# GRU layer, expert mixture with low-rank adapters, then a tanh recurrence

A Trainium2 kernel in raw Bass, and a series of changes to it. Each change is traced through the code, then its result is given.

The kernel works through 128 time steps in 16 chunks of eight steps, 256 columns a chunk, with the chunks offset so that the first recurrence, the expert layer, the adapter and the second recurrence run on different chunks at once. The tensor queue writes the matrix products into PSUM banks such as `ps_rh`, `ps_z`, `ps_a`, `ps_b`, `ps_c` and `ps_n`; the scalar queue applies tanh and Gelu, the vector queue does the gating and sums, Pool adds the final two terms for all but the last step, and SP moves chunks in and out. In each iteration the work of other chunks is fitted into `slot_a` and `slot_b` of the eight recurrence steps. After the loops, hand-written tails on the queues finish the last chunks, partly in halves. Explicit semaphores order everything across engines, most raised once per chunk, half or step and awaited by count.

## The inputs

The reference program's inputs, by name, type and shape:

~~~text
x: float32 [32, 128, 128]
cond_1024: float32 [32, 128]
L0_cond_W_z: float32 [128, 128]
L0_cond_U_z: float32 [128, 128]
L0_cond_C_z: float32 [128, 128]
L0_cond_b_z: float32 [128]
L0_cond_W_r: float32 [128, 128]
L0_cond_U_r: float32 [128, 128]
L0_cond_C_r: float32 [128, 128]
L0_cond_b_r: float32 [128]
L0_cond_W: float32 [128, 128]
L0_cond_U: float32 [128, 128]
L0_cond_C: float32 [128, 128]
L0_cond_b: float32 [128]
L1_cond_router_w: float32 [8, 128]
L1_cond_router_t_w: float32 [8, 128]
L1_cond_router_bias: float32 [8]
L1_cond_sw1: float32 [256, 128]
L1_cond_sw3: float32 [256, 128]
L1_cond_sw2: float32 [128, 256]
L1_cond_rw1: float32 [8, 64, 128]
L1_cond_rw2: float32 [8, 128, 64]
L2_cond_base_up: float32 [128, 128]
L2_cond_base_down: float32 [128, 128]
L2_cond_ln_gamma: float32 [128]
L2_cond_ln_beta: float32 [128]
L2_cond_W1: float32 [128, 128]
L2_cond_bias1: float32 [128]
L2_cond_W2: float32 [128, 4096]
L2_cond_bias2: float32 [4096]
L3_cond_Wx: float32 [128, 128]
L3_cond_Wh: float32 [128, 128]
L3_cond_b: float32 [128]
~~~

## The kernel

This version passes the check below. Parts that the changes do not touch are left out, as marked.

~~~python
import concourse.bass as bass
from concourse import mybir
from contextlib import ExitStack
B, T, D = 32, 128, 128
NE, HR, HS = 8, 64, 256
R = 8
ST = 8
NC = T // ST
CB = ST * B
GB = 16
ROUTER_EPS = 1e-9
LN_EPS = 1e-5
EULER = 2.718281828459045
V_R, V_Z, V_H, V_T, V_B, V_END = 0, 128, 256, 384, 392, 520
G_COND = 0
G_C = 96
G_W = G_C + 392
G_U = G_W + 384
G_END = G_U + 384
M_SW1, M_SW3, M_RW1, M_SW2, M_RW2, M_RT, M_RB = 0, 256, 512, 1024, 1280, 1792, 1800
M_END = M_RB + 16
A_DOWN, A_UP, A_W1, A_GAMMA, A_BETA, A_BIAS1, A_BIAS2, A_WX, A_WH = 0, 128, 256, 384, 385, 386, 387, 419, 547
A_END = A_WH + 128
K_ID, K_HOT, K_MASK, K_LT = 0, 128, 128 + CB, 128 + CB + GB
K_END = K_LT + NE * NE
A1, B1, A2, B2 = range(4)
def recurrent_stack_kernel(nc, x_t, gru_pack, add_rows, cond_nat, moe_pack, ada_pack, w2_pack, const_pack, out_t):
    f32, bf16, f32r = mybir.dt.float32, mybir.dt.bfloat16, mybir.dt.float32r
    ALU, ACT, AX = mybir.AluOpType, mybir.ActivationFunctionType, mybir.AxisListType
    ctx = ExitStack()
    with ctx:
        def sb(name, shape, dt=f32):
            return ctx.enter_context(nc.sbuf_tensor(name, shape, dt))
        def bank(name):
            return ctx.enter_context(nc.psum_tensor(name, [128, 512], f32))
        def sem(name):
            return ctx.enter_context(nc.semaphore(name))
# ... lines 38 to 100 left out
        LN_VAR, LN_OUT = 6, 7
# ... lines 102 to 126 left out
        def cols(s, n=1):
            return slice(s * B, (s + n) * B)
# ... lines 129 to 134 left out
        def wide(a):
            return a.unsqueeze(2).broadcast_to([128, 2, NE])
        MOE_BANKS, RNN_BANKS = (ps_a, ps_z[1]), (ps_n, ps_a)
        def has(c, lag):
            return not isinstance(c, int) or 0 <= c - lag < NC
        FIRST_LOOP, LAST_LOOP = 5, 14
        LAST = NC - 1
        HALF = (slice(0, CB // 2), slice(CB // 2, CB))
        HG = CB // 4
        ADAPTER_MM = (0, 0, 0, 0, 2, 3, 2, 2, 2, 3, 2, 4, 2, 4, 2, 4)
        EVACUATE = ((0, 4, 0), (0, 6, 0), (0, 7, 0), (1, 0, 0))
        WARM_START, WARM_SPLIT, WARM = 16, 22, ((4, 5), (0, 3), (1, 2))
        GATE_STEPS, OTHER = 17, 13
        RNN_EARLY = 3
# ... lines 149 to 157 left out
        def need(eng, semaphore, count):
            if not isinstance(count, int) or count > 0:
                eng.wait_ge(semaphore, count)
# ... lines 161 to 164 left out
        def _(sp):
            sp.dma_start(gru[:, 0:G_W], gru_pack[:, 0:G_W]).then_inc(s_cond_w, 16)
            sp.dma_start(xin[0][:, :], x_t[:, 0:CB]).then_inc(x_loaded[0], 16)
            sp.dma_start(gru[:, G_W:G_END], gru_pack[:, G_W:G_END]).then_inc(s_gru, 16)
            sp.dma_start(xin[1][:, :], x_t[:, CB:2 * CB]).then_inc(x_loaded[1], 16)
            sp.dma_start(rnn[1][:, cols(ST - 1)], gru_pack[:, 0:B]).then_inc(s_h30, 16)
            sp.dma_start(ada[:, :], ada_pack).then_inc(s_ada, 16)
            for m in range(4):
                sp.dma_start(w2[:, m], w2_pack[:, m]).then_inc(s_w2[m], 16)
            sp.dma_start(moe[:, :], moe_pack).then_inc(s_moe, 16)
            def iteration(h, p):
                c = 2 * h + p
                if has(c, -1) and not (isinstance(c, int) and c == 0):
                    sp.wait_ge(x0_ready, c)
                    sp.dma_start(xin[1 - p][:, :], x_t[:, bass.ds(c * CB + CB, CB)]).then_inc(x_loaded[1 - p], 16)
                if has(c, 3):
                    sp.wait_ge(y_ready, c - 2)
                    sp.dma_start(out_t[:, bass.ds((c - 3) * CB, CB)], yout[1 - p][:, :]).then_inc(y_stored[1 - p], 16)
            run_iterations(iteration, sp)
            iteration(NC // 2, 0)
            iteration(NC // 2, 1)
            for count_of, steps in ((y_ready, slice(0, CB - B)), (y_last, slice(CB - B, CB))):
                sp.wait_ge(count_of, NC if count_of is y_ready else 1)
                sp.dma_start(out_t[:, LAST * CB + steps.start:LAST * CB + steps.stop],
                             yout[1][:, steps]).then_inc(y_stored[1], 16)
            sp.wait_ge(y_stored[0], 16 * (NC // 2))
            sp.wait_ge(y_stored[1], 16 * (NC // 2 + 1))
        @block.gpsimd
        def _(pool):
# ... lines 194 to 213 left out
            def iteration(h, p):
# ... lines 215 to 225 left out
                if has(c, 3):
# ... lines 227 to 229 left out
                    pool.tensor_tensor(yout[1 - p][:, :], x2[1 - p][:, :], rnn[1 - p][:, :],
                                       ALU.add).then_inc(y_ready, 1)
            run_iterations(iteration, pool)
            iteration(NC // 2, 0)
            iteration(NC // 2, 1)
            pool.wait_ge(x2_half, 2)
            pool.wait_ge(n_ready, T - 1)
            pool.wait_ge(y_stored[1], 16 * (NC // 2 - 1))
            pool.tensor_tensor(yout[1][:, 0:CB - B], x2[1][:, 0:CB - B], rnn[1][:, 0:CB - B],
                               ALU.add).then_inc(y_ready, 1)
        @block.tensor
        def _(pe):
            mm = nc.tensor.matmul
            def keep_warm(n, bank_of_zeros=ps_n):
                for _ in range(n):
                    mm(bank_of_zeros[:, 0:256], filler[:, 0:128], filler[:, :], start=True, stop=True)
# ... lines 246 to 252 left out
            pe.wait_ge(s_const, 16)
            nc.tensor.transpose(ps_c[:, 0:B], lnbuf[:, 3, :], ident[0:B, 0:B]).then_inc(ln_tp, 1)
            keep_warm(WARM_SPLIT // 2)
            def high_product(out, w, s_hi, first):
                mm(out, w, s_hi, start=first, stop=False, skip_group_check=True)
            def high_products(out, w_hi, w_lo, s_hi, first):
                high_product(out, w_hi, s_hi, first)
                high_product(out, w_lo, s_hi, False)
            def low_product(out, w_hi, s_lo):
                return mm(out, w_hi, s_lo, start=False, stop=True, skip_group_check=True)
            def per_batch_terms(out, v, first):
                mm(out, vparts[:, v:v + 128], hot[:, :], start=first, stop=False, skip_group_check=True)
            def project_low(out, n):
                low_product(out, gate_hi[:, n * 128:(n + 1) * 128], x_lo[:, :])
            def gate_u(n):
                return u_scaled[:, n * 128:(n + 1) * 128]
            def project_r_terms(p):
                per_batch_terms(ps_rh[1 - p][:, 0:CB], V_R, True)
            def project_r(c, p):
                pe.wait_ge(x_hi_ready, c + 2)
                per_batch_terms(ps_rh[1 - p][:, CB:2 * CB], V_H, False)
                high_products(ps_rh[1 - p][:, 0:CB], gate_hi[:, 0:D], gate_lo[:, 0:D], x_hi[:, :], False)
            def project_h(p):
                w = slice(2 * D, 3 * D)
                high_products(ps_rh[1 - p][:, CB:2 * CB], gate_hi[:, w], gate_lo[:, w], x_hi[:, :], False)
            def project_rh_low(c, p):
                pe.wait_ge(x_lo_ready, c + 2)
                project_low(ps_rh[1 - p][:, 0:CB], 0)
                project_low(ps_rh[1 - p][:, CB:2 * CB], 2)
            def project_z(p, pieces):
                out, w = ps_z[1 - p][:, 0:CB], slice(D, 2 * D)
                for piece in pieces:
                    if piece == 0:
                        per_batch_terms(out, V_Z, True)
                    if piece == 1:
                        high_product(out, gate_hi[:, w], x_hi[:, :], False)
                    if piece == 2:
                        high_product(out, gate_lo[:, w], x_hi[:, :], False)
                    if piece == 3:
                        project_low(out, 1)
            def adapter_mm(part_rank):
# ... lines 294 to 302 left out
                if r == R - 1:
                    last.then_inc(w_mm, 1)
            def setup(c, s, slot):
                if c < 2:
                    keep_warm(WARM[c if c or s < 2 else 2][slot])
                if (c, s, slot) == (0, 0, 1):
                    pe.wait_ge(c_ready, 1)
                    mm(ps_c[:, 0:B], ada[:, A_W1:A_W1 + D], adah[:, 0, :], start=True, stop=True).then_inc(h2_mm, 1)
                if c == 0:
                    first = sum(ADAPTER_MM[:2 * s + slot])
                    for part_rank in range(first, first + ADAPTER_MM[2 * s + slot]):
                        adapter_mm(part_rank)
                if (c, s, slot) == (1, 1, 0):
                    pe.wait_ge(w_out, 4)
                    for k, m in enumerate((A1, B2)):
                        for g in range(2):
                            last = nc.tensor.transpose(ps_a[:, (2 * k + g) * 128:(2 * k + g + 1) * 128],
                                                       adapt[:, m, g * GB:(g + 1) * GB, :], ident)
                    last.then_inc(t_mm, 1)
# ... lines 322 to 331 left out
            def u_product():
                low_rank(A2, x1, u_mm)
            def v_product():
                low_rank(B1, mid, v_product_mm)
            def add_low_rank(c, masked, k, done):
                pe.wait_ge(masked, c - 1)
                for g in range(2):
                    last = mm(group(ps_a[:, 0:CB], g), adapt_t[:, k, g, :], proj[:, g], start=False, stop=True,
                              skip_group_check=True)
                last.then_inc(done, 1)
            def up_product_of_mid(c):
                pe.wait_ge(mid_ready, c - 1)
                mm(ps_a[:, 0:CB], ada[:, A_UP:A_UP + D], mid[:, :], start=True, stop=False, skip_group_check=True)
            def router(c, p):
# ... lines 346 to 349 left out
                for k in range(2):
# ... lines 351 to 353 left out
                    last = mm(ps_b[:, k * NE:(k + 1) * NE], hot[:, tile], vparts[:, V_T:V_T + NE],
                              start=False, stop=True)
                last.then_inc(router_mm, 1)
            def up_high(out, part, k):
                w = slice(k * 128, (k + 1) * 128)
                high_products(out[:, part * CB:(part + 1) * CB], up_hi[:, w], up_lo[:, w], x0_hi[:, :], part == 0)
            def up_low(out, part, k):
                return low_product(out[:, part * CB:(part + 1) * CB], up_hi[:, k * 128:(k + 1) * 128], x0_lo[:, :])
            def gates_by_row(half):
                out, wide = (ps_c, ps_b)[half], gates_wide[half]
                for k in range(2):
                    for tile in range(2):
                        last = nc.tensor.transpose(
                            out[:, k * CB + tile * 128:k * CB + (tile + 1) * 128],
                            wide[:, tile, 2 * k:2 * k + 2, :], ident)
                last.then_inc(gate_tp, 1)
            def moe_down(k, half, banks=(ps_a, ps_a)):
                col, src = (M_SW2 + k * 128, shared[:, k]) if k < 2 else (M_RW2 + (k - 2) * 128, hid[:, k - 2])
                part = slice(half * 128, (half + 1) * 128)
                first = k == 0 and (half == 0 or banks[0] is not banks[1])
                return mm(banks[half][:, part], moe[:, col:col + 128], src[:, part], start=first,
                          stop=(k == 5), skip_group_check=True)
            def slot_a(h, p, c, s):
                if isinstance(c, int):
                    setup(c, s, 0)
                if has(c, -1):
                    if s == 2:
                        project_r_terms(p)
                    if s == 5:
                        project_z(p, (0, 1, 2))
                    if s == 6 and not has(c, 1):
                        project_z(p, (3,))
                if has(c, 2):
                    if s == 0:
                        moe_down(5, 1).then_inc(moe_mm, 1)
                    if s == 1:
                        u_product()
                    if s == 3:
                        v_product()
                if has(c, 1):
                    if s == 0:
                        router(c, p)
                    if s == 1:
                        pe.wait_ge(x0_lo_ready, c)
                        up_low(ps_c, 0, 0)
                    if s == 2:
                        up_low(ps_b, 0, 2)
                        up_high(ps_b, 1, 3)
                        up_low(ps_b, 1, 3).then_inc(sw3_mm, 1)
                    if s == 3:
                        pe.wait_ge(sa_ready, c)
                        high_product(ps_c[:, 0:CB], up_hi[:, 4 * D:5 * D], x0_hi[:, :], True)
                    if s == 4:
                        pe.wait_ge(shared_ready, c)
                        up_high(ps_b, 0, 6)
                        up_high(ps_b, 1, 7)
                        up_low(ps_b, 0, 6)
                    if s == 5:
                        need(pe, x2_ready, c - 1)
                        moe_down(0, 0)
                    if s == 6:
                        pe.wait_ge(wide_ready, 2 * c - 1)
                        pe.wait_ge(gelu_ready, 2 * c - 1)
                        gates_by_row(0)
                        if has(c, -1):
                            project_z(p, (3,))
                    if s == 7:
                        pe.wait_ge(hid_ready, 2 * c - 1)
                        moe_down(2, 0)
                        moe_down(2, 1)
                        moe_down(3, 0)
            def rnn_step(q, k, step, out=ps_n):
                before = rnn[q][:, cols(k - 1)] if k else rnn[1 - q][:, cols(ST - 1)]
                need(pe, n_ready, step)
                if isinstance(step, int) and step == 0:
                    pe.wait_ge(s_h30, 16)
                mm(out[:, cols(k)], ada[:, A_WH:A_WH + D], before, start=False, stop=True,
                   skip_group_check=True).then_inc(n_mm, 1)
            def rnn_input(q, part, out=ps_n):
                mm(out[:, part], vparts[:, V_B:V_END], hot[:, part], start=True, stop=False,
                   skip_group_check=True)
                mm(out[:, part], ada[:, A_WX:A_WX + D], x2[q][:, part], start=False, stop=True,
                   skip_group_check=True)
            def second_recurrence(c, p, s):
                if s == ST - RNN_EARLY and has(c, 2):
                    pe.wait_ge(x2_ready, c - 1)
                    need(pe, n_ready, c * ST - 2 * ST)
                    rnn_input(p, slice(0, CB))
                if has(c, 3 if s < ST - RNN_EARLY else 2):
                    k = (s + RNN_EARLY) % ST
                    q = p if s >= ST - RNN_EARLY else 1 - p
                    rnn_step(q, k, RNN_STEP(c, s))
            def slot_b(h, p, c, s):
# ... lines 447 to 450 left out
                if has(c, 1):
                    if s == 0:
                        if isinstance(c, int) and c == 1:
                            pe.wait_ge(up_lo_ready, 2)
                        pe.wait_ge(x0_hi_ready, c)
                        up_high(ps_c, 0, 0)
                        up_high(ps_c, 1, 1)
                    if s == 1:
                        up_low(ps_c, 1, 1).then_inc(sw1_mm, 1)
                        pe.wait_ge(neg_ready, c)
                        up_high(ps_b, 0, 2)
                    if s == 3:
                        high_product(ps_c[:, 0:CB], up_lo[:, 4 * D:5 * D], x0_hi[:, :], False)
                        up_high(ps_c, 1, 5)
                        up_low(ps_c, 0, 4)
                        up_low(ps_c, 1, 5).then_inc(rw1_mm, 1)
                    if s == 4:
                        up_low(ps_b, 1, 7).then_inc(rw1_mm, 1)
                    if s == 5:
                        moe_down(0, 1)
                    if s == 6:
                        moe_down(1, 0)
                        moe_down(1, 1)
                        pe.wait_ge(wide_ready, 2 * c)
                        pe.wait_ge(gelu_ready, 2 * c)
                        gates_by_row(1)
                    if s == 7:
                        moe_down(3, 1)
                        pe.wait_ge(hid_ready, 2 * c)
                        moe_down(4, 0)
                        moe_down(4, 1)
# ... lines 482 to 490 left out
                        add_low_rank(c, vm_ready, 0, ada_mm)
                if has(c, -1):
                    if s == 2:
                        project_r(c, p)
                    if s == 3:
                        project_h(p)
                    if s == 4:
                        project_rh_low(c, p)
                if s == ST - RNN_EARLY:
                    second_recurrence(c, p, s)
            pe.wait_ge(v_ready, 2)
            pe.wait_ge(s_hot, 1)
            pe.wait_ge(gate_lo_ready, 1)
            project_r_terms(1)
            project_r(-1, 1)
            project_h(1)
            project_rh_low(-1, 1)
            project_z(1, range(4))
            def iteration(h, p):
                c = 2 * h + p
# ... lines 511 to 528 left out
            def step(chunk, k):
                out = RNN_BANKS[k * 2 // ST] if chunk == LAST else ps_n
                rnn_step(chunk % 2, k, chunk * ST + k, out)
            c = NC
            moe_down(5, 1).then_inc(moe_mm, 1)
            router(c, 0)
            step(LAST - 2, 3)
            pe.wait_ge(x0_hi_ready, c)
            up_high(ps_c, 0, 0)
            up_high(ps_c, 1, 1)
            down_product(c)
            u_product()
            pe.wait_ge(x0_lo_ready, c)
            up_low(ps_c, 0, 0)
            up_low(ps_c, 1, 1).then_inc(sw1_mm, 1)
            pe.wait_ge(neg_ready, c)
            up_high(ps_b, 0, 2)
            up_high(ps_b, 1, 3)
            up_low(ps_b, 0, 2)
            up_low(ps_b, 1, 3).then_inc(sw3_mm, 1)
            step(LAST - 2, 4)
            add_low_rank(c, um_ready, 1, pre_mm)
# ... lines 551 to 554 left out
            for half, read_out in enumerate((sa_ready, shared_ready)):
# ... lines 556 to 559 left out
                up_low(out, 0, k)
                up_low(out, 1, k + 1).then_inc(rw1_mm, 1)
                if half == 0:
                    step(LAST - 2, 7)
            add_low_rank(c, vm_ready, 0, ada_mm)
            pe.wait_ge(x2_ready, c - 1)
            pe.wait_ge(n_ready, LAST * ST - ST)
            rnn_input(0, slice(0, CB))
            step(LAST - 1, 0)
            for k in range(2):
                for half in range(2):
                    moe_down(k, half, MOE_BANKS)
            step(LAST - 1, 1)
            for half in range(2):
                pe.wait_ge(wide_ready, 2 * c - 1 + half)
                pe.wait_ge(gelu_ready, 2 * c - 1 + half)
                gates_by_row(half)
            step(LAST - 1, 2)
            for half in range(2):
                for k in range(2, 6):
                    if half == 0 and k in (2, 4, 5):
                        pe.wait_ge(hid_ready, 2 * c - 1 + (2, 4, 5).index(k))
                    last = moe_down(k, half, MOE_BANKS)
                last.then_inc(moe_half, 1)
                step(LAST - 1, 3 + half)
            def low_rank_half(h, part, src, ready, done):
                pe.wait_ge(ready, h + 1)
                for g in range(2):
                    last = mm((ps_b, ps_c)[h][:, g * HG:(g + 1) * HG], adapt[:, part, g * GB:(g + 1) * GB, :],
                              group(src[:, HALF[h]], g), start=(g == 0), stop=True, skip_group_check=True)
                last.then_inc(done, 1)
            def add_half(h, base, k, masked_half, done):
                pe.wait_ge(masked_half, h + 1)
                for g in range(2):
                    last = mm(group(base[h][:, 0:CB // 2], g), adapt_t[:, k, g, :],
                              proj[:, g, h * ST // 2:(h + 1) * ST // 2], start=False, stop=True,
                              skip_group_check=True)
                last.then_inc(done, 1)
            def u_half(h):
                low_rank_half(h, A2, x1, x1_half, u_mm_half)
                mm(ps_rh[h][:, 0:CB // 2], ada[:, A_DOWN:A_DOWN + D], x1[:, HALF[h]], start=True, stop=False,
                   skip_group_check=True)
            def v_half(h):
                low_rank_half(h, B1, mid, mid_half, v_mm_half)
                mm(ps_z[h][:, 0:CB // 2], ada[:, A_UP:A_UP + D], mid[:, HALF[h]], start=True, stop=False,
                   skip_group_check=True)
            u_half(0)
            step(LAST - 1, 5)
            u_half(1)
            add_half(0, ps_rh, 1, um_half, pre_half)
            step(LAST - 1, 6)
            add_half(1, ps_rh, 1, um_half, pre_half)
            step(LAST - 1, 7)
            v_half(0)
            v_half(1)
            add_half(0, ps_z, 0, vm_half, ada_half)
            add_half(1, ps_z, 0, vm_half, ada_half)
            pe.wait_ge(n_ready, LAST * ST)
            pe.wait_ge(x2_half, 1)
            rnn_input(1, HALF[0])
            step(LAST, 0)
            pe.wait_ge(x2_half, 2)
            rnn_input(1, HALF[1], RNN_BANKS[1])
            for k in range(1, ST):
                step(LAST, k)
                if k < ST - 1:
                    keep_warm(4, ps_rh[0])
        @block.scalar
        def _(act):
            act.dma_start(cond[:, :], cond_nat).then_inc(s_cond, 16)
            act.dma_start(rows[:, :], add_rows).then_inc(s_rows, 16)
            act.dma_start(const[:, :], const_pack).then_inc(s_const, 16)
            fn = nc.scalar.activation
# ... lines 633 to 642 left out
            def high_x0(c, p):
                act.wait_ge(x0_ready, c)
                fn(x0_hi[:, :], x0[1 - p][:, :], ACT.Copy).then_inc(x0_hi_ready, 1)
            def gelu_mid(c):
                act.wait_ge(pre_mm, c - 1)
                fn(mid[:, :], ps_a[:, 0:CB], ACT.Gelu).then_inc(mid_ready, 1)
            def tanh_w1(c):
                act.wait_ge(sw1_mm, c)
                fn(shared[:, :, :], ps_c[:, :].rearrange("p (k n) -> p k n", k=2),
                   ACT.Tanh, scale=0.5).then_inc(sig_ready, 1)
            def gelu_hidden(c, half):
                act.wait_ge(rw1_mm, 2 * c - 1 + half)
                fn(hid[:, 2 * half:2 * half + 2, :], (ps_c, ps_b)[half][:, :].rearrange(
                    "p (k n) -> p k n", k=2), ACT.Gelu).then_inc(gelu_ready, 1)
# ... lines 657 to 674 left out
            def widen(c, half):
                act.wait_ge(gates_ready, c)
                fn(gates_wide[half][:, :, :, :], gates[:, :, 4 * half:4 * half + 4].unsqueeze(3).broadcast_to(
                    [128, 2, NE // 2, HR]), ACT.Copy).then_inc(wide_ready, 1)
            def slot_b(h, c, p, s):
                if has(c, 1):
                    if s == 1:
                        tanh_w1(c)
                    if s in (3, 4):
                        gelu_hidden(c, s - 3)
                    if s == 5:
                        widen(c, 0)
                if s == 1 and has(c, 0) and has(c, -1):
                    act.wait_ge(x_loaded[1 - p], 16 * of_parity(h, p, -1))
                    fn(x_hi[:, :], xin[1 - p][:, :], ACT.Copy).then_inc(x_hi_ready, 1)
# ... lines 690 to 692 left out
            def iteration(h, p):
                c = 2 * h + p
                for s in range(ST):
                    if has(c, 0):
                        act.wait_ge(r_mm, c * ST + s + 1)
                        fn(rgate[:, :], ps_rh[p][:, cols(s)], ACT.Tanh, scale=0.5).then_inc(r_ready, 1)
                        act.wait_ge(z_mm, c * ST + s + 1)
                        fn(zgate[:, :], ps_z[p][:, cols(s)], ACT.Tanh, scale=0.5).then_inc(z_ready, 1)
                    slot_a(c, p, s)
                    if has(c, 0):
                        act.wait_ge(c_mm, c * ST + s + 1)
                        fn(cand[:, :], ps_rh[p][:, CB + s * B:CB + (s + 1) * B], ACT.Tanh).then_inc(cand_ready, 1)
                    if s == ST - RNN_EARLY:
                        slot_b(h, c, p, s)
# ... lines 707 to 715 left out
            def step(chunk, k):
                rnn_tanh(chunk % 2, k, chunk * ST + k, RNN_BANKS[k * 2 // ST] if chunk == LAST else ps_n)
            def gelu_mid_half(h):
                act.wait_ge(pre_half, h + 1)
                fn(mid[:, HALF[h]], ps_rh[h][:, 0:CB // 2], ACT.Gelu).then_inc(mid_half, 1)
            c = NC
            high_x0(c, 0)
# ... lines 723 to 728 left out
            gelu_hidden(c, 0)
            step(LAST - 2, 7)
            gelu_hidden(c, 1)
            step(LAST - 1, 0)
            widen(c, 0)
            widen(c, 1)
            for k in range(1, 6):
                step(LAST - 1, k)
            gelu_mid_half(0)
            step(LAST - 1, 6)
            gelu_mid_half(1)
            step(LAST - 1, 7)
            act.wait_ge(y_ready, NC - 2)
            for k in range(ST):
                step(LAST, k)
        @block.vector
        def _(dve):
            v = nc.vector
# ... lines 747 to 766 left out
            assert ln_count[0] == LN_OUT
            def split_terms(part, steps):
                for n in steps:
                    if n == 0:
# ... lines 771 to 773 left out
                    if n == 2:
                        v.tensor_copy(vtop[:, part], vres[:, part]).then_inc(v_mid_ready, 1)
                        dve.wait_ge(v_mid_ready, 1 if part.start == 0 else 2)
                        v.tensor_tensor(vparts[64:96, part], vres[64:96, part], vtop[64:96, part],
                                        ALU.subtract).then_inc(v_ready, 1)
            dve.wait_ge(s_rows, 16)
            dve.wait_ge(v_mm, 1)
# ... lines 781 to 786 left out
            def setup(c, s, slot):
                if c == 0 and s in (0, 1) and slot:
                    split_terms(slice(V_T, V_END), ((0, 1), (2,))[s])
                if c == 0 and s in (5, 6) and slot:
                    part = slice((s - 5) * 512, (s - 4) * 512)
                    dve.wait_ge(up_hi_ready, s - 4)
                    v.tensor_tensor(up_lo[:, part], moe[:, part], up_hi[:, part].bitcast(f32),
                                    ALU.subtract).then_inc(up_lo_ready, 1)
                if (c, s, slot) in EVACUATE:
                    m = EVACUATE.index((c, s, slot))
                    dve.wait_ge(w_mm, m + 1)
                    out = adapt[:, m].rearrange("p b r -> p r b")
                    bias = ada[:, A_BIAS2 + m * R:A_BIAS2 + (m + 1) * R].unsqueeze(2).broadcast_to([128, R, B])
                    v.tensor_tensor(out, (ps_a, ps_b, ps_c, ps_a)[m][:, 0:CB].rearrange("p (r b) -> p r b", b=B),
                                    bias, ALU.add).then_inc(w_out, 1)
                if (c, s, slot) == (1, 1, 0):
                    dve.wait_ge(t_mm, 1)
                    v.tensor_copy(adapt_t[:, :, :, :].rearrange("p k g n -> p (k g n)"), ps_a[:, :]).then_inc(t_out, 1)
            def masked(c, done, out_sem):
                dve.wait_ge(done, c - 1)
                v.tensor_tensor(proj[:, :, :, :].rearrange("p g t b -> p (g t) b"),
                                ps_a[:, CB:2 * CB].rearrange("p (n b) -> p n b", b=GB),
                                mask.unsqueeze(1).broadcast_to([128, 2 * ST, GB]), ALU.mult).then_inc(out_sem, 1)
            def gate_steps(c, steps):
                done = (c - 1) * (GATE_STEPS - 1)
                def after(n):
                    dve.wait_ge(gate_chain, done + n + 1)
                for n in steps:
                    if n == 0:
                        dve.wait_ge(sum_ready, c)
                        ins = v.reciprocal(score, expneg[:, 1, :].rearrange("p (k e) -> p k e", k=2))
                    if n == 1:
                        after(0)
                        ins = v.tensor_tensor(biased, score, moe[:, M_RB:M_RB + 2 * NE].rearrange(
                            "p (k e) -> p k e", k=2), ALU.add)
                    if n == 2:
                        after(1)
                        ins = v.tensor_tensor(at_least, by_j, by_e, ALU.is_ge)
                    if n == 3:
                        ins = v.tensor_tensor(above, by_j, by_e, ALU.is_gt)
                    if n == 4:
                        after(2)
                        ins = v.tensor_tensor(at_least, at_least, lt.unsqueeze(1).broadcast_to([128, 2, NE, NE]),
                                              ALU.mult)
                    if n == 5:
                        after(4)
                        ins = v.tensor_tensor(beats, above, at_least, ALU.max)
                    if n == 6:
                        after(5)
                        ins = v.reduce_sum(rank, beats, axis=AX.X)
                    if n == 7:
                        after(6)
                        ins = v.tensor_scalar(chosen, rank, 2.0, None, ALU.is_lt)
                    if n == 8:
                        after(7)
                        ins = v.tensor_tensor(picked, chosen, score, ALU.mult)
                    if n == 9:
                        after(8)
                        ins = v.reduce_sum(den, picked, axis=AX.X)
                    if n == 10:
                        after(9)
                        ins = v.tensor_scalar(ok, den, ROUTER_EPS, 2.0, ALU.is_gt, ALU.mult)
                    if n == 11:
                        ins = v.tensor_scalar(den_eps, den, ROUTER_EPS, None, ALU.add)
                    if n == 12:
                        after(11)
                        ins = v.reciprocal(rden, den_eps)
                    if n == 13:
                        ins = v.tensor_scalar(other, ok, -0.5, 1.0, ALU.mult, ALU.add)
                    if n == 14:
                        after(12)
                        ins = v.tensor_tensor(scale, ok, rden, ALU.mult)
                    if n == 15:
                        after(14)
                        ins = v.tensor_tensor(scaled_gates, picked, wide(scale), ALU.mult)
                    if n == 16:
                        after(15)
                        dve.wait_ge(even_ready, c)
                        v.tensor_tensor(gates[:, :, :], scaled_gates, even_gates, ALU.add).then_inc(gates_ready, 1)
                    else:
                        ins.then_inc(gate_chain, 1)
            def flat(t):
                return t.rearrange("p k n -> p (k n)")
            def gate_half(c, half):
                dve.wait_ge(gate_tp, 2 * c - 1 + half)
                part = flat(hid[:, 2 * half:2 * half + 2, :])
                v.tensor_tensor(part, part, (ps_c, ps_b)[half][:, :], ALU.mult).then_inc(hid_ready, 1)
            def negate_logits(c):
                dve.wait_ge(router_mm, c)
                v.tensor_scalar(neglog[:, :], ps_b[:, 0:2 * NE], -1.0, None, ALU.mult).then_inc(neg_ready, 1)
            def low_x0(c, p):
                dve.wait_ge(x0_hi_ready, c)
                v.tensor_tensor(x0_lo[:, :], x0[1 - p][:, :], x0_hi[:, :].bitcast(f32),
                                ALU.subtract).then_inc(x0_lo_ready, 1)
            def silu_w1(c):
                dve.wait_ge(sig_ready, c)
                v.scalar_tensor_tensor(flat(shared[:, :, :]), flat(shared[:, :, :]), 1.0, ps_c[:, :],
                                       ALU.add, ALU.mult).then_inc(sa_ready, 1)
            def times_w3(c):
                dve.wait_ge(sw3_mm, c)
                dve.wait_ge(sa_ready, c)
                v.tensor_tensor(flat(shared[:, :, :]), flat(shared[:, :, :]), ps_b[:, :],
                                ALU.mult).then_inc(shared_ready, 1)
            def make_x1(part, p, src, done, count, ready):
                dve.wait_ge(done, count)
                v.scalar_tensor_tensor(x1[:, part], src[:, part], 1.0 / 6.0, x0[p][:, part], ALU.mult,
                                       ALU.add).then_inc(ready, 1)
            def make_x2(c, p):
                dve.wait_ge(ada_mm, c - 1)
                need(dve, y_ready, c - 3)
                v.scalar_tensor_tensor(x2[p][:, :], x1[:, :], 2.0, ps_a[:, 0:CB], ALU.mult,
                                       ALU.add).then_inc(x2_ready, 1)
            def slot_a(c, p, s):
                if isinstance(c, int):
                    setup(c, s, 0)
                if has(c, 2):
                    if s == 0:
                        make_x1(slice(0, CB), p, ps_a, moe_mm, c - 1, x1_ready)
                    if s == 1:
                        masked(c, u_mm, um_ready)
                if has(c, 1):
                    if s == 0:
                        negate_logits(c)
                    if s == 2:
                        gate_steps(c, range(0, 3))
                    if s == 3:
                        times_w3(c)
                    if s == 4:
                        gate_steps(c, range(6, 9))
                    if s == 5:
                        gate_steps(c, range(12, GATE_STEPS))
                    if s == 6:
                        dve.wait_ge(gelu_ready, 2 * c - 1)
                        gate_half(c, 0)
            def slot_b(c, p, s):
                if isinstance(c, int):
                    setup(c, s, 1)
                if has(c, 2):
                    if s == 3:
                        masked(c, v_product_mm, vm_ready)
                    if s == 4:
                        make_x2(c, p)
                if has(c, 1):
                    if s == 0:
                        low_x0(c, p)
                    if s == 2:
                        silu_w1(c)
                        gate_steps(c, range(3, 4))
                    if s == 3:
                        gate_steps(c, range(4, 6))
                    if s == 4:
                        gate_steps(c, range(9, 12))
                    if s == 6:
                        gate_half(c, 1)
                if s == ST - 1 and has(c, 0):
                    dve.wait_ge(h_ready, c * ST + ST)
                    v.scalar_tensor_tensor(x0[p][:, :], hist[p][:, :], 0.5, xin[p][:, :], ALU.mult,
                                           ALU.add).then_inc(x0_ready, 1)
            def iteration(h, p):
                c = 2 * h + p
                for s in range(ST):
                    g = c * ST + s
                    before = hist[p][:, cols(s - 1)] if s else hist[1 - p][:, cols(ST - 1)]
                    if has(c, 0):
                        dve.wait_ge(r_ready, g + 1)
                        v.scalar_tensor_tensor(rh[:, :], rgate[:, :], 1.0, before, ALU.add,
                                               ALU.mult).then_inc(rh_ready, 1)
                        dve.wait_ge(z_ready, g + 1)
                        v.scalar_tensor_tensor(keep[:, :], zgate[:, :], 1.0, before, ALU.subtract,
                                               ALU.mult).then_inc(keep_ready, 1)
                    slot_a(c, p, s)
                    if has(c, 0):
                        dve.wait_ge(keep_ready, g + 1)
                        dve.wait_ge(cand_ready, g + 1)
                        v.scalar_tensor_tensor(take[:, :], zgate[:, :], 1.0, cand[:, :], ALU.add,
                                               ALU.mult).then_inc(take_ready, 1)
                        dve.wait_ge(take_ready, g + 1)
                        v.scalar_tensor_tensor(hist[p][:, cols(s)], keep[:, :], -0.5, take[:, :], ALU.mult,
                                               ALU.add).then_inc(h_ready, 1)
                    slot_b(c, p, s)
            run_iterations(iteration, dve)
            c = NC
            make_x1(slice(0, CB), 0, ps_a, moe_mm, c - 1, x1_ready)
            negate_logits(c)
            low_x0(c, 0)
            masked(c, u_mm, um_ready)
            silu_w1(c)
            times_w3(c)
            gate_steps(c, range(0, 4))
            masked(c, v_product_mm, vm_ready)
            gate_steps(c, range(4, 10))
            make_x2(c, 0)
            gate_steps(c, range(10, GATE_STEPS))
            gate_half(c, 0)
            dve.wait_ge(gate_tp, 2 * c)
            for k in range(2):
                v.tensor_tensor(hid[:, 2 + k, :], hid[:, 2 + k, :], ps_b[:, k * CB:(k + 1) * CB],
                                ALU.mult).then_inc(hid_ready, 1)
            for h in range(2):
                make_x1(HALF[h], 1, MOE_BANKS[h], moe_half, h + 1, x1_half)
            def masked_half(h, done, ready):
                dve.wait_ge(done, h + 1)
                v.tensor_tensor(proj[:, :, h * ST // 2:(h + 1) * ST // 2, :],
                                (ps_b, ps_c)[h][:, 0:2 * HG].rearrange("p (g t b) -> p g t b", g=2, b=GB),
                                mask.unsqueeze(1).unsqueeze(1).broadcast_to([128, 2, ST // 2, GB]),
                                ALU.mult).then_inc(ready, 1)
            for h in range(2):
                masked_half(h, u_mm_half, um_half)
            for h in range(2):
                masked_half(h, v_mm_half, vm_half)
            for h in range(2):
                dve.wait_ge(ada_half, h + 1)
                dve.wait_ge(y_ready, NC - 2)
                v.scalar_tensor_tensor(x2[1][:, HALF[h]], x1[:, HALF[h]], 2.0, ps_z[h][:, 0:CB // 2], ALU.mult,
                                       ALU.add).then_inc(x2_half, 1)
            dve.wait_ge(y_stored[1], 16 * (NC // 2 - 1))
            dve.wait_ge(n_ready, T)
            dve.wait_ge(x2_half, 2)
            v.tensor_tensor(yout[1][:, CB - B:CB], x2[1][:, CB - B:CB], rnn[1][:, CB - B:CB],
                            ALU.add).then_inc(y_last, 1)
_INPUTS = ["x_t", "gru_pack", "add_rows", "cond_nat", "moe_pack", "ada_pack", "w2_pack", "const_pack"]
def kernel(**inputs):
    import numpy as np
    import concourse.bacc as bacc
    from concourse import mybir as mb
    from concourse.bass_utils import run_bass_kernel_spmd
# ... lines 1013 to 1022 left out
    moe_pack = np.concatenate(
        [n(1, "sw1").T, n(1, "sw3").T, n(1, "rw1").reshape(NE * HR, D).T,
         n(1, "sw2").T.reshape(2, 128, D).transpose(1, 0, 2).reshape(128, 2 * D),
         n(1, "rw2").transpose(0, 2, 1).reshape(NE // 2, 2 * HR, D).transpose(1, 0, 2).reshape(128, NE // 2 * D),
         n(1, "router_w").T, np.broadcast_to(np.tile(n(1, "router_bias"), 2), (128, 2 * NE))], axis=1)
# ... lines 1028 to 1033 left out
    for part in range(3):
        hot[part * B:(part + 1) * B] = np.tile(np.eye(B, dtype=f32), (1, ST))
# ... lines 1036 to 1042 left out
    for name in _INPUTS:
        v = np.ascontiguousarray(values[name])
        arrays[name + "_dram"] = v
        args.append(nc.dram_tensor(name + "_dram", v.shape, mb.dt.from_np(v.dtype), kind="ExternalInput").ap())
    args.append(nc.dram_tensor("out_dram", (D, T * B), mb.dt.float32, kind="ExternalOutput").ap())
# ... lines 1048 to 1051 left out
~~~

## The check

Each version is built for the chip and then run in the instruction-level simulator with its race detector on. The run must end, and the outputs must be finite and agree with the reference within bounds. A version can fail by a data race (a PSUM bank conflict among them), a semaphore race, a deadlock, NaN or inf, wrong values, a read of memory that it has not written, or a refusal by the build. The simulator fills memory that was never written with NaN and refuses most reads of bytes that still belong to an earlier tile.

## Change 1, to the kernel above

~~~diff
--- before.py
+++ after.py
@@ -574,14 +574,18 @@
                 pe.wait_ge(wide_ready, 2 * c - 1 + half)
                 pe.wait_ge(gelu_ready, 2 * c - 1 + half)
                 gates_by_row(half)
+            step(LAST - 1, 1)
+            pe.wait_ge(hid_ready, 2 * c - 1)
+            for half in range(2):
+                moe_down(2, half, MOE_BANKS)
+                moe_down(3, half, MOE_BANKS)
             step(LAST - 1, 2)
-            for half in range(2):
-                for k in range(2, 6):
-                    if half == 0 and k in (2, 4, 5):
-                        pe.wait_ge(hid_ready, 2 * c - 1 + (2, 4, 5).index(k))
-                    last = moe_down(k, half, MOE_BANKS)
-                last.then_inc(moe_half, 1)
-                step(LAST - 1, 3 + half)
+            pe.wait_ge(hid_ready, 2 * c)
+            moe_down(4, 0, MOE_BANKS)
+            moe_down(4, 1, MOE_BANKS)
+            pe.wait_ge(hid_ready, 2 * c + 1)
+            moe_down(5, 0, MOE_BANKS).then_inc(moe_half, 1)
+            moe_down(5, 1, MOE_BANKS).then_inc(moe_half, 1)
             def low_rank_half(h, part, src, ready, done):
                 pe.wait_ge(ready, h + 1)
                 for g in range(2):
@@ -604,16 +608,18 @@
                 mm(ps_z[h][:, 0:CB // 2], ada[:, A_UP:A_UP + D], mid[:, HALF[h]], start=True, stop=False,
                    skip_group_check=True)
             u_half(0)
-            step(LAST - 1, 5)
+            step(LAST - 1, 3)
             u_half(1)
             add_half(0, ps_rh, 1, um_half, pre_half)
-            step(LAST - 1, 6)
+            step(LAST - 1, 4)
             add_half(1, ps_rh, 1, um_half, pre_half)
-            step(LAST - 1, 7)
             v_half(0)
+            step(LAST - 1, 5)
             v_half(1)
             add_half(0, ps_z, 0, vm_half, ada_half)
+            step(LAST - 1, 6)
             add_half(1, ps_z, 0, vm_half, ada_half)
+            step(LAST - 1, 7)
             pe.wait_ge(n_ready, LAST * ST)
             pe.wait_ge(x2_half, 1)
             rnn_input(1, HALF[0])
~~~

The change reorders the tensor queue's tail, so that the last `moe_down` calls run half by half per `k` and the `step(LAST - 1, k)` calls sit at new places. Two things are to be checked: whether each `step(LAST - 1, k)` adds its product to `ps_n` and raises `n_mm` exactly once, and whether `v_half` and those steps are ordered compatibly with the scalar queue's `gelu_mid_half`.

The line `step(LAST - 1, 1)` ahead of the `gates_by_row` loop is outside the diff and stays; the diff adds a second one behind that loop. Both run `rnn_step` for step 14 * 8 + 1 = 113 on `ps_n`, columns 32:64. The first raises `n_mm` to 114, which supplies the scalar queue's `step(LAST - 1, 1)`, whose `rnn_tanh` is handed `ps_n`. The second waits only in `need(pe, n_ready, step)` for 113, already given by step 112's tanh. The loop between waits for `wide_ready` 32, and `widen(c, 1)` stands just before step 113's tanh on the scalar queue. The repeated write is therefore unordered against that read, in one bank, which the Trainium skill's PSUM page calls a collision.

The repeat also adds its `start=False` product twice, but values are compared only after the run; the conflict comes first.

Later, `v_half(0)` waits for `mid_half` before tensor step 117, while the scalar queue places step 117 before `gelu_mid_half(0)`. Only the surplus increment, 112 + 5 + 1 = 118, opens that circle.

Verdict: it fails with a data race.

Result: the version failed with a data race.

~~~text
PsumBankConflict: PSUM bank conflict (core 0): PE WRITE(ps_n) and the earlier Activation READ(ps_n) both use PSUM bank 4, partitions 0-31, and nothing orders them: the earlier instruction is Activation instruction #636 and engine PE is only synchronized with Activation instructions through #635. Two engines may not access one 2048-byte PSUM bank within the same 32-partition quadrant at the same time, reads included and whether or not their bytes overlap (here partitions 0-127 on Activation and 0-127 on PE): the bank is one single-ported RAM per partition and the hardware does not arbitrate. On trn2 the NEFF runs to completion and NRT reports TRAINIUM_NC_ERROR_TYPE_PSUM_COLLISION (NRT_EXEC_COMPLETED_WITH_ERR, code 1004), a colliding read can return corrupted data and a colliding Activation or DVE write is mostly dropped; measured for every pairing of a PE write, an Activation read or write and a DVE read or write in one block, clean across quadrants and across banks. Order the two with a semaphore wait, or put them on different banks. (neuron-cc's scheduler fences such pairs, in a pass concourse does not run; Tile serializes the accesses to each PSUM bank.)
[cut]
~~~

## Change 2, to the kernel above

This one passes the check and is taken as given; later changes start from it.

~~~diff
--- before.py
+++ after.py
@@ -266,10 +266,9 @@
                 low_product(out, gate_hi[:, n * 128:(n + 1) * 128], x_lo[:, :])
             def gate_u(n):
                 return u_scaled[:, n * 128:(n + 1) * 128]
-            def project_r_terms(p):
-                per_batch_terms(ps_rh[1 - p][:, 0:CB], V_R, True)
             def project_r(c, p):
                 pe.wait_ge(x_hi_ready, c + 2)
+                per_batch_terms(ps_rh[1 - p][:, 0:CB], V_R, True)
                 per_batch_terms(ps_rh[1 - p][:, CB:2 * CB], V_H, False)
                 high_products(ps_rh[1 - p][:, 0:CB], gate_hi[:, 0:D], gate_lo[:, 0:D], x_hi[:, :], False)
             def project_h(p):
@@ -376,13 +375,6 @@
             def slot_a(h, p, c, s):
                 if isinstance(c, int):
                     setup(c, s, 0)
-                if has(c, -1):
-                    if s == 2:
-                        project_r_terms(p)
-                    if s == 5:
-                        project_z(p, (0, 1, 2))
-                    if s == 6 and not has(c, 1):
-                        project_z(p, (3,))
                 if has(c, 2):
                     if s == 0:
                         moe_down(5, 1).then_inc(moe_mm, 1)
@@ -402,15 +394,17 @@
                         up_low(ps_b, 1, 3).then_inc(sw3_mm, 1)
                     if s == 3:
                         pe.wait_ge(sa_ready, c)
-                        high_product(ps_c[:, 0:CB], up_hi[:, 4 * D:5 * D], x0_hi[:, :], True)
+                        up_high(ps_c, 0, 4)
                     if s == 4:
                         pe.wait_ge(shared_ready, c)
                         up_high(ps_b, 0, 6)
                         up_high(ps_b, 1, 7)
                         up_low(ps_b, 0, 6)
+                        up_low(ps_b, 1, 7).then_inc(rw1_mm, 1)
                     if s == 5:
                         need(pe, x2_ready, c - 1)
                         moe_down(0, 0)
+                        moe_down(0, 1)
                     if s == 6:
                         pe.wait_ge(wide_ready, 2 * c - 1)
                         pe.wait_ge(gelu_ready, 2 * c - 1)
@@ -460,16 +454,12 @@
                         pe.wait_ge(neg_ready, c)
                         up_high(ps_b, 0, 2)
                     if s == 3:
-                        high_product(ps_c[:, 0:CB], up_lo[:, 4 * D:5 * D], x0_hi[:, :], False)
                         up_high(ps_c, 1, 5)
                         up_low(ps_c, 0, 4)
                         up_low(ps_c, 1, 5).then_inc(rw1_mm, 1)
-                    if s == 4:
-                        up_low(ps_b, 1, 7).then_inc(rw1_mm, 1)
                     if s == 5:
-                        moe_down(0, 1)
+                        moe_down(1, 0)
                     if s == 6:
-                        moe_down(1, 0)
                         moe_down(1, 1)
                         pe.wait_ge(wide_ready, 2 * c)
                         pe.wait_ge(gelu_ready, 2 * c)
@@ -494,14 +484,16 @@
                         project_r(c, p)
                     if s == 3:
                         project_h(p)
+                        project_rh_low(c, p)
                     if s == 4:
-                        project_rh_low(c, p)
+                        project_z(p, (0, 1, 2))
+                    if s == 6:
+                        project_z(p, (3,))
                 if s == ST - RNN_EARLY:
                     second_recurrence(c, p, s)
             pe.wait_ge(v_ready, 2)
             pe.wait_ge(s_hot, 1)
             pe.wait_ge(gate_lo_ready, 1)
-            project_r_terms(1)
             project_r(-1, 1)
             project_h(1)
             project_rh_low(-1, 1)
@@ -569,19 +561,22 @@
             for k in range(2):
                 for half in range(2):
                     moe_down(k, half, MOE_BANKS)
-            step(LAST - 1, 1)
             for half in range(2):
                 pe.wait_ge(wide_ready, 2 * c - 1 + half)
                 pe.wait_ge(gelu_ready, 2 * c - 1 + half)
                 gates_by_row(half)
+            step(LAST - 1, 1)
+            pe.wait_ge(hid_ready, 2 * c - 1)
+            for half in range(2):
+                moe_down(2, half, MOE_BANKS)
+                moe_down(3, half, MOE_BANKS)
             step(LAST - 1, 2)
-            for half in range(2):
-                for k in range(2, 6):
-                    if half == 0 and k in (2, 4, 5):
-                        pe.wait_ge(hid_ready, 2 * c - 1 + (2, 4, 5).index(k))
-                    last = moe_down(k, half, MOE_BANKS)
-                last.then_inc(moe_half, 1)
-                step(LAST - 1, 3 + half)
+            pe.wait_ge(hid_ready, 2 * c)
+            moe_down(4, 0, MOE_BANKS)
+            moe_down(4, 1, MOE_BANKS)
+            pe.wait_ge(hid_ready, 2 * c + 1)
+            moe_down(5, 0, MOE_BANKS).then_inc(moe_half, 1)
+            moe_down(5, 1, MOE_BANKS).then_inc(moe_half, 1)
             def low_rank_half(h, part, src, ready, done):
                 pe.wait_ge(ready, h + 1)
                 for g in range(2):
@@ -604,16 +599,18 @@
                 mm(ps_z[h][:, 0:CB // 2], ada[:, A_UP:A_UP + D], mid[:, HALF[h]], start=True, stop=False,
                    skip_group_check=True)
             u_half(0)
-            step(LAST - 1, 5)
+            step(LAST - 1, 3)
             u_half(1)
             add_half(0, ps_rh, 1, um_half, pre_half)
-            step(LAST - 1, 6)
+            step(LAST - 1, 4)
             add_half(1, ps_rh, 1, um_half, pre_half)
-            step(LAST - 1, 7)
             v_half(0)
+            step(LAST - 1, 5)
             v_half(1)
             add_half(0, ps_z, 0, vm_half, ada_half)
+            step(LAST - 1, 6)
             add_half(1, ps_z, 0, vm_half, ada_half)
+            step(LAST - 1, 7)
             pe.wait_ge(n_ready, LAST * ST)
             pe.wait_ge(x2_half, 1)
             rnn_input(1, HALF[0])
@@ -622,8 +619,7 @@
             rnn_input(1, HALF[1], RNN_BANKS[1])
             for k in range(1, ST):
                 step(LAST, k)
-                if k < ST - 1:
-                    keep_warm(4, ps_rh[0])
+                keep_warm(1, ps_rh[0])
         @block.scalar
         def _(act):
             act.dma_start(cond[:, :], cond_nat).then_inc(s_cond, 16)
@@ -732,12 +728,14 @@
             step(LAST - 1, 0)
             widen(c, 0)
             widen(c, 1)
-            for k in range(1, 6):
+            step(LAST - 1, 1)
+            step(LAST - 1, 2)
+            step(LAST - 1, 3)
+            gelu_mid_half(0)
+            step(LAST - 1, 4)
+            gelu_mid_half(1)
+            for k in range(5, ST):
                 step(LAST - 1, k)
-            gelu_mid_half(0)
-            step(LAST - 1, 6)
-            gelu_mid_half(1)
-            step(LAST - 1, 7)
             act.wait_ge(y_ready, NC - 2)
             for k in range(ST):
                 step(LAST, k)
~~~

## Change 3, on top of change 2

~~~diff
--- before.py
+++ after.py
@@ -409,8 +409,6 @@
                         pe.wait_ge(wide_ready, 2 * c - 1)
                         pe.wait_ge(gelu_ready, 2 * c - 1)
                         gates_by_row(0)
-                        if has(c, -1):
-                            project_z(p, (3,))
                     if s == 7:
                         pe.wait_ge(hid_ready, 2 * c - 1)
                         moe_down(2, 0)
@@ -619,7 +617,8 @@
             rnn_input(1, HALF[1], RNN_BANKS[1])
             for k in range(1, ST):
                 step(LAST, k)
-                keep_warm(1, ps_rh[0])
+                if k < ST - 1:
+                    keep_warm(4, ps_rh[0])
         @block.scalar
         def _(act):
             act.dma_start(cond[:, :], cond_nat).then_inc(s_cond, 16)
@@ -728,14 +727,12 @@
             step(LAST - 1, 0)
             widen(c, 0)
             widen(c, 1)
-            step(LAST - 1, 1)
-            step(LAST - 1, 2)
-            step(LAST - 1, 3)
+            for k in range(1, 6):
+                step(LAST - 1, k)
             gelu_mid_half(0)
-            step(LAST - 1, 4)
+            step(LAST - 1, 6)
             gelu_mid_half(1)
-            for k in range(5, ST):
-                step(LAST - 1, k)
+            step(LAST - 1, 7)
             act.wait_ge(y_ready, NC - 2)
             for k in range(ST):
                 step(LAST, k)
~~~

The change removes `project_z(p, (3,))` from `slot_a`, alters the closing `keep_warm` calls, and moves `gelu_mid_half` later among the scalar queue's steps. Two things are to be checked: whether `ps_z[1 - p]` receives its low product from `slot_b` for every chunk, and whether the waits on `n_mm` and `mid_half` form no cycle between the scalar order and the tensor queue's `v_half` and `step(LAST - 1, k)`.

`slot_b` calls `project_z(p, (0, 1, 2))` at `s == 4` and `project_z(p, (3,))` at `s == 6`, both under the same `if has(c, -1):`. For `c` from 0 to 14 this projects chunks 1 to 15, and `project_z(1, range(4))` before the loops projects chunk 0. Each chunk gets one low product. The `keep_warm` calls carry no wait and no increment.

On the tensor queue, steps 0 to 4 of chunk 14 stand before `v_half(0)`. `rnn_step` raises `n_mm` once per step, so the count there is 14 * 8 + 5 = 117. `v_half(0)` then waits for `mid_half` 1, and `step(LAST - 1, 5)` is behind it; matmuls start in program order.

`mid_half` is raised by `gelu_mid_half(0)`, now placed after `for k in range(1, 6):` on the scalar queue. The last pass of that loop is step 117, whose tanh needs the product that brings `n_mm` to 118. That product is the tensor queue's `step(LAST - 1, 5)`, behind `v_half(0)`. `mid_half` stays 0, `n_mm` stays 117, and neither queue moves.

Verdict: it deadlocks.

Result: the version deadlocked.

~~~text
DeadlockException: Deadlock detected!
simulate(): machine quiescent with 47 timeline(s) still parked — deadlock:
  core 0 I-133: parked on SemWait { wait: SyncWait { sync_type: semaphore, id: 183, ant_name: Some("y_ready"), wait_mode: sem_ge_imm, wait_value: Some(15), wait_reg: None }, receive_overhead_ns: 0 }
  core 0 I-1718: parked on DeviceAcquire { device: Engine { engine: PE, component: WAIT_STAGE }, role: OTHER, parts: DeviceParts { mask: 65535, mode: 0 } }
  core 0 I-1718: parked on SemWait { wait: SyncWait { sync_type: semaphore, id: 189, ant_name: Some("mid_half"), wait_mode: sem_ge_imm, wait_value: Some(1), wait_reg: None }, receive_overhead_ns: 29 }
  core 0 I-1719: parked on DeviceAcquire { device: Engine { engine: PE, component: WAIT_STAGE }, role: OTHER, parts: DeviceParts { mask: 65535, mode: 0 } }
[cut]
~~~

## Change 4, on top of change 2

~~~diff
--- before.py
+++ after.py
@@ -409,8 +409,6 @@
                         pe.wait_ge(wide_ready, 2 * c - 1)
                         pe.wait_ge(gelu_ready, 2 * c - 1)
                         gates_by_row(0)
-                        if has(c, -1):
-                            project_z(p, (3,))
                     if s == 7:
                         pe.wait_ge(hid_ready, 2 * c - 1)
                         moe_down(2, 0)
@@ -997,7 +995,6 @@
                 dve.wait_ge(y_ready, NC - 2)
                 v.scalar_tensor_tensor(x2[1][:, HALF[h]], x1[:, HALF[h]], 2.0, ps_z[h][:, 0:CB // 2], ALU.mult,
                                        ALU.add).then_inc(x2_half, 1)
-            dve.wait_ge(y_stored[1], 16 * (NC // 2 - 1))
             dve.wait_ge(n_ready, T)
             dve.wait_ge(x2_half, 2)
             v.tensor_tensor(yout[1][:, CB - B:CB], x2[1][:, CB - B:CB], rnn[1][:, CB - B:CB],
~~~

The change removes `project_z(p, (3,))` from `slot_a` and the vector queue's wait on `y_stored[1]` before its final add. Two things are to be checked: whether the earlier store out of `yout[1]` is ordered before the vector engine writes that buffer's last `B` columns, and whether `slot_b` still adds the low product to `ps_z[1 - p]` for every chunk.

SP's `iteration` stores chunk `c - 3` out of `yout[1 - p]`, so `yout[1]` is read for the odd chunks 1 to 13: seven stores, 16 * 7 = 112 on `y_stored[1]`. The store of chunk 13 is issued at `c` = 16 behind `sp.wait_ge(y_ready, c - 2)`, 14, and reads all 256 columns. The vector engine's last add writes columns 224:256 of the same buffer.

The waits left close before that add are `y_ready` at `NC - 2` = 14, `ada_half`, `n_ready` at 128 and `x2_half` at 2. The count 14 is the one that lets the store begin, and the scalar queue's own `y_ready` wait uses it too. Pool does wait for 112, but its next `y_ready` increment is the 16th, which the vector queue does not await. The Trainium skill's DMA page makes the full completion count the proof that a transfer is over, so the store of chunk 13 can still be reading when the add overwrites its last step.

In `slot_b`, `project_z(p, (3,))` at `s == 6` still runs once for every `has(c, -1)`, after `s == 4` opened the bank.

Verdict: it fails with a data race.

Result: the version failed with a data race.

~~~text
RaceCondition: Single-core race (core 0)
WRITE(yout1) without proper synchronization with prior op READ(yout1) that updates y_stored1 to 112, but this WRITE only waited on y_stored1 >= 96. The prior op is SDMA packets on HWDGE queue of SP (qSPDynamicHW) engines 0,1,2,3,4,5,6,7,8,9,10,11,12,13,14,15 (#38 on engine 0).
Prior Instruction I-131 :  SP DMACopy wait:S[y_ready]>=14 out=[dt.float32@out_dram_set+3328:[[4096, 128], [1, 256]]] in=[dt.float32@yout1_set:[[256, 128], [1, 256]]] queue=qSPDynamicHW mode=Copy oob_is_err=True cce_op=AluOpType.bypass single_packet=False ant_dge_precooked=True  update:S[y_stored1]+=16
[cut]
~~~

## Change 5, on top of change 2

~~~diff
--- before.py
+++ after.py
@@ -409,8 +409,6 @@
                         pe.wait_ge(wide_ready, 2 * c - 1)
                         pe.wait_ge(gelu_ready, 2 * c - 1)
                         gates_by_row(0)
-                        if has(c, -1):
-                            project_z(p, (3,))
                     if s == 7:
                         pe.wait_ge(hid_ready, 2 * c - 1)
                         moe_down(2, 0)
@@ -899,16 +897,20 @@
                     setup(c, s, 0)
                 if has(c, 2):
                     if s == 0:
-                        make_x1(slice(0, CB), p, ps_a, moe_mm, c - 1, x1_ready)
-                    if s == 1:
-                        masked(c, u_mm, um_ready)
+                        dve.wait_ge(moe_mm, c - 1)
+                        v.scalar_tensor_tensor(x1[:, :], ps_a[:, 0:CB], 1.0 / 6.0, x0[p][:, :], ALU.mult,
+                                               ALU.add).then_inc(x1_ready, 1)
                 if has(c, 1):
                     if s == 0:
-                        negate_logits(c)
+                        dve.wait_ge(router_mm, c)
+                        v.tensor_scalar(neglog[:, :], ps_b[:, 0:2 * NE], -1.0, None, ALU.mult).then_inc(neg_ready, 1)
                     if s == 2:
                         gate_steps(c, range(0, 3))
                     if s == 3:
-                        times_w3(c)
+                        dve.wait_ge(sw3_mm, c)
+                        dve.wait_ge(sa_ready, c)
+                        v.tensor_tensor(flat(shared[:, :, :]), flat(shared[:, :, :]), ps_b[:, :],
+                                        ALU.mult).then_inc(shared_ready, 1)
                     if s == 4:
                         gate_steps(c, range(6, 9))
                     if s == 5:
@@ -916,6 +918,9 @@
                     if s == 6:
                         dve.wait_ge(gelu_ready, 2 * c - 1)
                         gate_half(c, 0)
+                if has(c, 2):
+                    if s == 1:
+                        masked(c, u_mm, um_ready)
             def slot_b(c, p, s):
                 if isinstance(c, int):
                     setup(c, s, 1)
@@ -923,12 +928,19 @@
                     if s == 3:
                         masked(c, v_product_mm, vm_ready)
                     if s == 4:
-                        make_x2(c, p)
+                        dve.wait_ge(ada_mm, c - 1)
+                        need(dve, y_ready, c - 3)
+                        v.scalar_tensor_tensor(x2[p][:, :], x1[:, :], 2.0, ps_a[:, 0:CB], ALU.mult,
+                                               ALU.add).then_inc(x2_ready, 1)
                 if has(c, 1):
                     if s == 0:
-                        low_x0(c, p)
+                        dve.wait_ge(x0_hi_ready, c)
+                        v.tensor_tensor(x0_lo[:, :], x0[1 - p][:, :], x0_hi[:, :].bitcast(f32),
+                                        ALU.subtract).then_inc(x0_lo_ready, 1)
                     if s == 2:
-                        silu_w1(c)
+                        dve.wait_ge(sig_ready, c)
+                        v.scalar_tensor_tensor(flat(shared[:, :, :]), flat(shared[:, :, :]), 1.0, ps_c[:, :],
+                                               ALU.add, ALU.mult).then_inc(sa_ready, 1)
                         gate_steps(c, range(3, 4))
                     if s == 3:
                         gate_steps(c, range(4, 6))
@@ -963,45 +975,6 @@
                                                ALU.add).then_inc(h_ready, 1)
                     slot_b(c, p, s)
             run_iterations(iteration, dve)
-            c = NC
-            make_x1(slice(0, CB), 0, ps_a, moe_mm, c - 1, x1_ready)
-            negate_logits(c)
-            low_x0(c, 0)
-            masked(c, u_mm, um_ready)
-            silu_w1(c)
-            times_w3(c)
-            gate_steps(c, range(0, 4))
-            masked(c, v_product_mm, vm_ready)
-            gate_steps(c, range(4, 10))
-            make_x2(c, 0)
-            gate_steps(c, range(10, GATE_STEPS))
-            gate_half(c, 0)
-            dve.wait_ge(gate_tp, 2 * c)
-            for k in range(2):
-                v.tensor_tensor(hid[:, 2 + k, :], hid[:, 2 + k, :], ps_b[:, k * CB:(k + 1) * CB],
-                                ALU.mult).then_inc(hid_ready, 1)
-            for h in range(2):
-                make_x1(HALF[h], 1, MOE_BANKS[h], moe_half, h + 1, x1_half)
-            def masked_half(h, done, ready):
-                dve.wait_ge(done, h + 1)
-                v.tensor_tensor(proj[:, :, h * ST // 2:(h + 1) * ST // 2, :],
-                                (ps_b, ps_c)[h][:, 0:2 * HG].rearrange("p (g t b) -> p g t b", g=2, b=GB),
-                                mask.unsqueeze(1).unsqueeze(1).broadcast_to([128, 2, ST // 2, GB]),
-                                ALU.mult).then_inc(ready, 1)
-            for h in range(2):
-                masked_half(h, u_mm_half, um_half)
-            for h in range(2):
-                masked_half(h, v_mm_half, vm_half)
-            for h in range(2):
-                dve.wait_ge(ada_half, h + 1)
-                dve.wait_ge(y_ready, NC - 2)
-                v.scalar_tensor_tensor(x2[1][:, HALF[h]], x1[:, HALF[h]], 2.0, ps_z[h][:, 0:CB // 2], ALU.mult,
-                                       ALU.add).then_inc(x2_half, 1)
-            dve.wait_ge(y_stored[1], 16 * (NC // 2 - 1))
-            dve.wait_ge(n_ready, T)
-            dve.wait_ge(x2_half, 2)
-            v.tensor_tensor(yout[1][:, CB - B:CB], x2[1][:, CB - B:CB], rnn[1][:, CB - B:CB],
-                            ALU.add).then_inc(y_last, 1)
 _INPUTS = ["x_t", "gru_pack", "add_rows", "cond_nat", "moe_pack", "ada_pack", "w2_pack", "const_pack"]
 def kernel(**inputs):
     import numpy as np
~~~

The change removes `project_z(p, (3,))` from `slot_a`, writes several vector helpers inline in the slots, and deletes the vector code after `run_iterations(iteration, dve)`. Two things are to be checked: whether each inlined body keeps its helper's buffers, waits and increments, and whether `x1_half`, `um_half`, `vm_half`, `x2_half`, `hid_ready` and `y_last` still reach every count that other queues wait for.

The inlined `make_x1` keeps `moe_mm` at `c - 1`, `ps_a[:, 0:CB]`, `x0[p]` and `x1_ready`. The bodies of `negate_logits`, `times_w3`, `make_x2`, `low_x0` and `silu_w1` likewise keep operands, waits and increments, and `masked` moves past a block that does nothing at `s == 1`.

SP and Pool call `iteration(NC // 2, 0)` after `run_iterations`, so the loops cover `c` = 0 to 15. Under `has(c, 2)` the vector queue raises `x1_ready` for `c` = 2 to 15, 14 times. The 15th, for chunk 14, was the deleted `make_x1(slice(0, CB), 0, ...)`. The tensor tail still multiplies that `x1` in `down_product(c)` and `u_product()`, so it stops there, at a wait in the lines left out. Right behind stands `pe.wait_ge(x0_lo_ready, c)`, 16 against 15 raised.

Also behind is `.then_inc(sw1_mm, 1)`, the 16th, which `tanh_w1` needs, and `step(LAST - 2, 4)`, without which `rnn[1]` for chunk 13 is never finished. Pool's sum and SP's wait for `y_ready` 14 hang on it. The deleted increments of `x1_half`, `hid_ready`, `x2_half` and `y_last` are missing further on.

Verdict: it deadlocks.

Result: the version deadlocked.

~~~text
DeadlockException: Deadlock detected!
simulate(): machine quiescent with 55 timeline(s) still parked — deadlock:
  core 0 I-131: parked on SemWait { wait: SyncWait { sync_type: semaphore, id: 183, ant_name: Some("y_ready"), wait_mode: sem_ge_imm, wait_value: Some(14), wait_reg: None }, receive_overhead_ns: 0 }
  core 0 I-1617: parked on DeviceAcquire { device: Engine { engine: PE, component: WAIT_STAGE }, role: OTHER, parts: DeviceParts { mask: 65535, mode: 0 } }
  core 0 I-1617: parked on SemWait { wait: SyncWait { sync_type: semaphore, id: 174, ant_name: Some("x1_ready"), wait_mode: sem_ge_imm, wait_value: Some(15), wait_reg: None }, receive_overhead_ns: 29 }
  core 0 I-1618: parked on DeviceAcquire { device: Engine { engine: PE, component: WAIT_STAGE }, role: OTHER, parts: DeviceParts { mask: 65535, mode: 0 } }
[cut]
~~~

## Change 6, on top of change 2

~~~diff
--- before.py
+++ after.py
@@ -409,8 +409,6 @@
                         pe.wait_ge(wide_ready, 2 * c - 1)
                         pe.wait_ge(gelu_ready, 2 * c - 1)
                         gates_by_row(0)
-                        if has(c, -1):
-                            project_z(p, (3,))
                     if s == 7:
                         pe.wait_ge(hid_ready, 2 * c - 1)
                         moe_down(2, 0)
~~~

The change removes the `project_z(p, (3,))` call from `slot_a` at `s == 6`, leaving the one in `slot_b`. Two things are to be checked: whether the remaining call adds the low product to `ps_z[1 - p]` for every chunk after piece 0 has opened the accumulation, and whether `x_lo` still holds that chunk's low part when `slot_b` reads it.

Under one `if has(c, -1):`, `slot_b` calls `project_z(p, (0, 1, 2))` at `s == 4` and `project_z(p, (3,))` at `s == 6`. Piece 0 is `per_batch_terms(out, V_Z, True)`, which opens the accumulation; piece 3 is `project_low(out, 1)`, with `start=False`. `has(c, -1)` holds for `c` = 0 to 14 and for a loop variable, which gives chunks 1 to 15; `project_z(1, range(4))` before the loops gives chunk 0. Matmuls complete in program order, so every chunk receives exactly one low product after its opening.

`project_rh_low(c, p)` in `slot_b` at `s == 3` waits for `x_lo_ready` at `c + 2`, the count for chunk `c + 1`, and the `s == 6` product follows it on the same queue. The scalar engine copies the following chunk's `x_hi` only at `s == 1` of the next iteration, behind its waits for `r_mm` of that iteration's first steps, and a remainder of that chunk needs this copy first. The deleted matmul held no wait and no increment, so every order of the passing version it starts from remains, and `x_lo` is still chunk `c + 1`'s when read.

Verdict: it passes the check.

Result: the version passed the check.
